# A change to a kernel

A Trainium2 kernel in Tile. Each change is traced through the code before it is run; then its result is given, and at the end why.

## The inputs

From the reference program:

~~~python
kernel_name = 'mk_conv_preact_d2_conv_nchw256_c8e142'
def setup_inputs(seed: int = 0):
    np.random.seed(seed)
    _w = jnp.asarray
    def _rec_inputs():
        import jax
        import jax.numpy as jnp
        _gk = jax.random.key(seed)
        x = -0.0003482 + 1 * jax.random.normal(jax.random.fold_in(_gk, 1), (8, 256, 96, 96), jnp.float32)
        return x
    x = _rec_inputs()
    def _L0_conv_setup():
        import jax, jax.numpy as jnp
        import numpy as np
        NUM_HEADS = 8
        EPS = 1e-12
        def pconv(x, w, b=None):
            y = jnp.einsum('bchw,oc->bohw', x, w)
            if b is not None:
                y = y + b[None, :, None, None]
            return y
        def l2_normalize_lastdim(z):
            n = jnp.sqrt(jnp.sum(jnp.real(z * jnp.conj(z)), axis=-1, keepdims=True))
            return z / jnp.maximum(n, EPS)
        key = jax.random.key(seed)
        ks = jax.random.split(key, 9)
        b, c, h, w = (8, 256, 96, 96)
        scale = 0.02
        x = jax.random.normal(ks[0], (b, c, h, w), dtype=jnp.float32)
        w1 = jax.random.normal(ks[1], (c, c), dtype=jnp.float32) * scale
        b1 = jax.random.normal(ks[2], (c,), dtype=jnp.float32) * scale
        w2 = jax.random.normal(ks[3], (c, c), dtype=jnp.float32) * scale
        b2 = jax.random.normal(ks[4], (c,), dtype=jnp.float32) * scale
        w3 = jax.random.normal(ks[5], (c, c), dtype=jnp.float32) * scale
        b3 = jax.random.normal(ks[6], (c,), dtype=jnp.float32) * scale
        w_out = jax.random.normal(ks[7], (c, c), dtype=jnp.float32) * scale
        temperature = jnp.ones((NUM_HEADS, 1, 1), dtype=jnp.float32)
        return {'x': x, 'w1': w1, 'b1': b1, 'w2': w2, 'b2': b2, 'w3': w3, 'b3': b3, 'w_out': w_out, 'temperature': temperature}
    _L0_conv_all = _L0_conv_setup()
    _L0_conv_in = {k: v for k, v in _L0_conv_all.items() if k in ('w1', 'b1', 'w2', 'b2', 'w3', 'b3', 'w_out', 'temperature', )}
    del _L0_conv_all
    def _L1_conv_setup():
        import jax, jax.numpy as jnp
        import numpy as np
        EPS = 1e-06
        key = jax.random.key(seed)
        ks = jax.random.split(key, 7)
        B, C, H, W = (8, 256, 128, 128)
        ratio = 8
        d = C // ratio
        x = jax.random.normal(ks[0], (B, C, H, W), dtype=jnp.float32)
        Wq = jax.random.normal(ks[1], (d, C), dtype=jnp.float32) * 0.05
        bq = jax.random.normal(ks[2], (d,), dtype=jnp.float32) * 0.05
        Wk = jax.random.normal(ks[3], (d, C), dtype=jnp.float32) * 0.05
        bk = jax.random.normal(ks[4], (d,), dtype=jnp.float32) * 0.05
        Wv = jax.random.normal(ks[5], (C, C), dtype=jnp.float32) * 0.05
        bv = jax.random.normal(ks[6], (C,), dtype=jnp.float32) * 0.05
        return {'x': x, 'Wq': Wq, 'bq': bq, 'Wk': Wk, 'bk': bk, 'Wv': Wv, 'bv': bv}
    _L1_conv_all = _L1_conv_setup()
    _L1_conv_in = {k: v for k, v in _L1_conv_all.items() if k in ('Wq', 'bq', 'Wk', 'bk', 'Wv', 'bv', )}
    del _L1_conv_all
    return {
        "x": x,
        "L0_conv_w1": _L0_conv_in["w1"],
        "L0_conv_b1": _L0_conv_in["b1"],
        "L0_conv_w2": _L0_conv_in["w2"],
        "L0_conv_b2": _L0_conv_in["b2"],
        "L0_conv_w3": _L0_conv_in["w3"],
        "L0_conv_b3": _L0_conv_in["b3"],
        "L0_conv_w_out": _L0_conv_in["w_out"],
        "L0_conv_temperature": _L0_conv_in["temperature"],
        "L1_conv_Wq": _L1_conv_in["Wq"],
        "L1_conv_bq": _L1_conv_in["bq"],
        "L1_conv_Wk": _L1_conv_in["Wk"],
        "L1_conv_bk": _L1_conv_in["bk"],
        "L1_conv_Wv": _L1_conv_in["Wv"],
        "L1_conv_bv": _L1_conv_in["bv"],
    }
~~~

## The kernel

This version passes the check below. Parts that the changes do not touch are left out, as marked.

~~~python
from contextlib import ExitStack
from math import pi, sin
import concourse.bass as bass
import concourse.tile as tile
from concourse import mybir
from concourse.masks import make_identity
from concourse._compat import with_exitstack
F32 = mybir.dt.float32
AF = mybir.ActivationFunctionType
ALU = mybir.AluOpType
AX = mybir.AxisListType
P = 128
KC = 2
HEAD = 32
D = 32
ROWS = 8
TR = 4
G = 4
NB8 = 8
NZ = 33
NH = 8
GN_EPS = 1e-5
NORM_EPS = 1e-12
KSUM_EPS = 1e-6
@with_exitstack
def two_layer_kernel(ctx: ExitStack, tc: tile.TileContext, x, w1t, b1, w2t, b2, w3, b3, wot, temp,
                     wqt, bq, wkt, bk, wvt, bv, gavg, gmat, tmat, out):
    nc = tc.nc
    B, C, H, W = x.shape
    HW = H * W
    NT = H // ROWS
    TW = ROWS * W
    CH = 384
    PR = CH // W
    NC = HW // CH
    NB = 4
    NS = NC // NB
    HB = W // 2
    AW = HW + 16
    LO = AW - 2 * NS * CH
    NG = H // 2 // G
    NQ = W // 32
    assert C == KC * P and H == W and TW == 2 * CH and NT == 2 * NS and NC == 2 * NT and W <= P and NG % 2 == 0 and TR == G
    assert C == 32 * NB8 and W == 32 * NQ and PR * W == CH and HB % PR == 0 and NG * 2 * G == H
    const = ctx.enter_context(tc.tile_pool(name="const", bufs=1))
    one = ctx.enter_context(tc.tile_pool(name="one", bufs=1))
    two = ctx.enter_context(tc.tile_pool(name="two", bufs=2))
    four = ctx.enter_context(tc.tile_pool(name="four", bufs=4))
    ring = ctx.enter_context(tc.tile_pool(name="ring", bufs=5))
    psum = ctx.enter_context(tc.tile_pool(name="psum", bufs=5, space=bass.MemoryType.PSUM))
    dram = ctx.enter_context(tc.tile_pool(name="dram", bufs=1, space=bass.MemoryType.DRAM))
    pacc = ctx.enter_context(tc.tile_pool(name="pacc", bufs=3, space=bass.MemoryType.PSUM))
    x_v = x.rearrange("b (k p) h w -> b p k (h w)", p=P)
    out_v = out.rearrange("b (k p) h w -> b p k (h w)", p=P)
    arenas = [const.tile([P, KC, AW], F32, name=f"arena{i}") for i in range(2)]
    def x_of(b):
        return arenas[b % 2]
    def y_of(b):
        return arenas[1 - b % 2]
    def acc_tile(name):
        return pacc.tile([P, 512], F32, tag="acc", name=name)
    def ring_tile(name):
        return ring.tile([P, 2 * NQ * (C + 2)], F32, tag="ring", name=name)
    def ps_tile(name):
        return psum.tile([P, 512], F32, tag="ps", name=name)
    def load_x(b, t):
        nc.sync.dma_start(out=x_of(b)[:, :, t * TW:(t + 1) * TW], in_=x_v[b, :, :, t * TW:(t + 1) * TW])
    SG = NB8 * 2 * W
    TO = 2 * SG + 4
    def staged(b, v, at=0):
        return x_of(b)[:, v % 2, at * SG:at * SG + SG + at]
    def turned(b):
        return [x_of(b)[:, c, TO:TO + 2 * NQ * C].rearrange("p (q r n) -> p q r n", q=NQ, r=2) for c in range(2)]
    def load_grouped(b, v):
        xs = x[b].rearrange("(c i) h w -> i c h w", i=32)
        if 2 * v == NG:
            m = H // 2
            f, g = (staged(b, v, i)[:, 0:C].rearrange("p (c w) -> p c w", c=NB8) for i in range(2))
            for q in range(NQ):
                s = slice(32 * q, 32 * q + 32)
                n = 32 if q else 31
                o = W + 1 - 32 * (q + 1)
# ... lines 83 to 86 left out
        for a in range(G):
            h, s = 2 * (G * v + a), slice(32 * a, 32 * a + 32)
            nc.sync.dma_start(out=f[s], in_=xs[:, :, h:h + 2].rearrange("p c r w -> p c (r w)"))
            if h:
# ... lines 91 to 96 left out
    ident = const.tile([P, P], F32, name="ident")
    make_identity(nc, ident)
    ones = const.tile([P, P], F32, name="ones")
    nc.vector.memset(ones, 1.0)
    mask4 = const.tile([P, D + 4], F32, name="mask4")
    nc.vector.memset(mask4, 0.0)
    gsel = const.tile([P, NZ, 4], F32, name="gsel")
    nc.vector.memset(gsel, 0.0)
    esel = const.tile([P, 4], F32, name="esel")
    nc.vector.memset(esel, 0.0)
    for j in range(4):
        s = slice(32 * j, 32 * j + 32)
        nc.vector.memset(mask4[s, 4 + j:5 + j], 1.0)
        nc.vector.memset(mask4[s, 12 + j:D + 4:4], 1.0)
        nc.vector.memset(esel[s, j:j + 1], 1.0 / HEAD)
    rep4 = const.tile([P, P], F32, name="rep4")
    sel8 = const.tile([P, 8 * D], F32, name="sel8")
    NX = 4
    WI = 15
    xT = const.tile([P, NX, 2, C + 2], F32, name="xT")
    gavg_sb = const.tile([P, P], F32, name="gavg_sb")
    gri = setup[:, 6 * W:6 * W + 2 * P]
    pw = const.tile([P, 1], F32, name="pw")
    nc.vector.memset(pw, 1.0)
    nc.vector.memset(pw[0:32], 0.5 ** 0.5)
    hw2 = const.tile([P, 1], F32, name="hw2")
    nc.vector.memset(hw2, -2.0 * HW)
    for m in range(KC):
        nc.vector.memset(hw2[32 * m:32 * m + 1], 2.0 * HW)
    epsb = const.tile([P, 1], F32, name="epsb")
    nc.vector.memset(epsb, GN_EPS)
    wo = const.tile([P, KC, C], F32, name="wo")
    wo_v = wot.rearrange("(n q) o -> q n o", q=HEAD)
    wkq0 = const.tile([P, KC, 2, D], F32, name="wkq0")
    b12 = const.tile([P, 2, P], F32, name="b12")
    b3col = const.tile([P, KC], F32, name="b3col")
    bkq4 = const.tile([P, 2], F32, name="bkq4")
    tcol = const.tile([P, KC], F32, name="tcol")
    def load_small():
        nc.gpsimd.memset(b12[0:64], 0.0)
        yield
        for c, v in enumerate((b1, b2)):
            for m in range(KC):
                nc.sync.dma_start(out=b12[32 * m:32 * m + 1, c, :], in_=v[m * P:(m + 1) * P].unsqueeze(0))
        yield
        for c, v in enumerate((bk, bq)):
            nc.sync.dma_start(out=bkq4[:, c:c + 1], in_=bass.AP(v.tensor, v.offset, [[0, 4], [1, 32], [1, 1]]))
        for k in range(KC):
            nc.sync.dma_start(out=tcol[:, k:k + 1], in_=bass.AP(temp.tensor, temp.offset + 4 * k, [[1, 4], [0, HEAD], [1, 1]]))
        yield
        for c, v in enumerate((wkt, wqt)):
            nc.sync.dma_start(out=wkq0[:, :, c, :], in_=v.rearrange("(k p) o -> p k o", p=P))
        nc.sync.dma_start(out=b3col, in_=b3.rearrange("(k p) -> p k", p=P))
        yield
        nc.sync.dma_start(out=wo[:, 0, :], in_=bass.AP(wot.tensor, wot.offset, [[C, 16], [HEAD * C, NH], [1, C]]))
        for j in range(16):
            nc.sync.dma_start(out=wo[NH * j:NH * j + NH, 1, :], in_=wo_v[HEAD - j if j else 16])
            if j % 4 == 3:
                yield
    csn = const.tile([P, 3, H], F32, name="csn")
    N = H // 2
# ... lines 158 to 163 left out
    rt = dram.tile([H, 2 * W], F32, name="rt")
    NP = NG
    RW = TR * (W + 2) + P - W
    rx = dram.tile([NP + 1, W, RW], F32, name="rx")
    xtd = dram.tile([2, NG // 2, P, 2 * NQ * C], F32, name="xtd")
    xtm = dram.tile([W, C], F32, name="xtm")
    def tables():
        pcs = ps_tile("pcs")
        for c in range(2):
            nc.tensor.matmul(pcs[0:H, c:c + 1], lhsT=csn[0:1, c, :], rhs=ones[0:1, 0:1], start=True, stop=True)
# ... lines 174 to 186 left out
        v = rt[0:N + 1, 1:]
        nc.sync.dma_start(out=rows[:, :, 1:W + 1], in_=bass.AP(v.tensor, v.offset, [[1, W], [2 * W, N + 1], [1, W]]))
        nc.scalar.copy(rows[:, :, 0:1], csn[0:W, 2, 0:N + 1].unsqueeze(2))
        nc.scalar.mul(rows[:, :, W + 1:W + 2], csn[0:W, 2, 0:N + 1].unsqueeze(2), -1.0)
        nc.scalar.copy(big[:, (N + 1) * (W + 2):], csn[0:W, 2, 0:P - W])
        yield
        for q in range(NQ):
            s = slice(32 * q, 32 * q + 32)
            v = big[s, 0:NP * TR * (W + 2)]
            src = bass.AP(v.tensor, v.offset, [list(v.ap[0]), [TR * (W + 2), NP], [1, RW]])
            nc.sync.dma_start(out=rx[0:NP].rearrange("i (j q) w -> q j i w", q=NQ)[q], in_=src)
        nc.sync.dma_start(out=rx[NP][:, 0:P + 2], in_=big[:, N * (W + 2):N * (W + 2) + P + 2])
# ... lines 199 to 201 left out
        for j in range(4):
# ... lines 203 to 205 left out
            nc.vector.tensor_copy(gsel[:, 32, j:j + 1], gri[:, o + 16:o + 17])
        nc.vector.reduce_sum(rep4[:, 0:D], ident.rearrange("p (j d) -> p d j", d=D), axis=AX.X)
        for j in range(1, 4):
            nc.vector.tensor_copy(rep4[:, 32 * j:32 * j + 32], rep4[:, 0:D])
        nc.vector.tensor_copy(sel8.rearrange("p (i d) -> p i d", d=D), rep4[:, 0:8].unsqueeze(2).to_broadcast([P, 8, D]))
        nc.vector.tensor_scalar_mul(csn[:, 0:2, N + 1:H], csn[:, 0:2, N + 1:H], -1.0)
        yield from load_small()
    def tm_tile(name):
        return four.tile([P, 2 * (C + 2)], F32, tag="tm", name=name)[0:W, 0:RW]
    def stats_chunk(st, b, c, k):
        nc.vector.bn_stats(out=st[:, k, c, :], in_=x_of(b)[:, k, c * CH:(c + 1) * CH])
    def new_stats(name):
        return one.tile([P, KC, NC, 6], F32, tag="st", name=name)
    def aggregate(mv, st, k):
        nc.vector.bn_aggr(out=mv[:, k, :], in_=st[:, k, :, :].rearrange("p n s -> p (n s)"))
    def group_norm(mv, name, first=2):
        yield first
        pm = ps_tile(f"gm_{name}")
        nc.tensor.matmul(pm[:, 0:KC], lhsT=gavg_sb, rhs=mv[:, :, 0], start=True, stop=True)
        pv = ps_tile(f"gv_{name}")
        nc.tensor.matmul(pv[:, 0:KC], lhsT=gavg_sb, rhs=mv[:, :, 1], start=True, stop=False)
        dm = two.tile([P, KC], F32, tag="dm", name=f"dm_{name}")
        nc.vector.tensor_sub(dm, mv[:, :, 0], pm[:, 0:KC])
        dv = two.tile([P, KC], F32, tag="dv", name=f"dv_{name}")
        nc.scalar.activation(dv, dm, AF.Square)
        nmean = two.tile([P, KC], F32, tag="nmean", name=f"nmean_{name}")
        nc.vector.tensor_scalar_mul(nmean, pm[:, 0:KC], -1.0)
        yield 1
        nc.tensor.matmul(pv[:, 0:KC], lhsT=gavg_sb, rhs=dv, start=False, stop=True)
        sd = two.tile([P, KC], F32, tag="sd", name=f"sd_{name}")
        nc.scalar.activation(sd, pv[:, 0:KC], AF.Sqrt, bias=epsb)
        rstd = two.tile([P, KC], F32, tag="rstd", name=f"rstd_{name}")
        nc.vector.reciprocal(rstd, sd)
        return nmean, rstd, dm
    s0 = {}
    R2 = 0.5 ** 0.5
    def finish(stage):
        for _ in stage:
            pass
    held = {}
    def release(key):
        if next(held.get(key, iter(())), None) is None:
            held.pop(key, None)
# ... lines 249 to 252 left out
    def place(u):
        own, k, o = places[u]
        return (x_of(0) if own else y_of(0))[0:W, k, o:o + 2 * N2]
    def first_loads():
        nc.sync.dma_start(out=t0[:, 0:2 * W], in_=tmat[0, :, W:3 * W])
        x0 = x_of(0)
        def load(lo, hi):
            nc.sync.dma_start(out=x0[:, :, lo * W:hi * W], in_=x_v[0, :, :, lo * W:hi * W])
        for lo, hi in ((0, 4), (H - 4, H), (4, 8), (H - 8, H - 4), (8, 16), (H - 16, H - 8)):
            load(lo, hi)
        yield
        load(16, 24)
        yield
        for lo in (H - 24, 24, H - 32):
            load(lo, lo + 8)
        yield
        for t in range(4, NT // 2):
# ... lines 270 to 272 left out
    def first_sums():
        b = 0
        x0 = x_of(0)
        acc = [acc_tile(f"acc{c}_{b}") for c in range(2)]
        CB = C + 2
        NU = H // 4
        eos, gs = {}, {}
        xr = x0[:, :, 0:HW].rearrange("p k (h w) -> p k h w", w=W)
        def mirrored(u):
            nr = 2 if u < NU else 1
            g = two.tile([P, CH], F32, tag="v16", name=f"g_{b}_{u}")[:, 0:KC * nr * W].rearrange("p (k r w) -> p k r w", k=KC, r=nr)
            h = H - 2 * u
            parts = [(g, xr[:, :, h:h - nr:-1])] if u else [(g[:, :, r:r + 1], xr[:, :, (H - r) % H:(H - r) % H + 1]) for r in range(nr)]
            for to, v in parts:
                nc.scalar.copy(to[:, :, :, 1:W], v[:, :, :, W - 1:0:-1])
                nc.scalar.copy(to[:, :, :, 0:1], v[:, :, :, 0:1])
            return g
        def turn(u):
# ... lines 291 to 295 left out
            for c in range(2):
                pt = ps_tile(f"x_{b}_{u}_{c}")
                for r in range(nr):
                    for k in range(KC):
                        v = g[:, k, r, :] if c else xr[:, k, 2 * u + r, :]
                        nc.tensor.transpose(pt[0:W, r * C + k * P:r * C + (k + 1) * P], v, ident)
                copy = nc.vector.tensor_copy if c else nc.scalar.copy
                copy(t[:, c * N2:c * N2 + nr * C], pt[0:W, 0:nr * C])
        def pair(u):
            nr = 2 if u < NU else 1
            eo = ring_tile(f"eo_{b}_{u}")[0:W, 0:2 * nr * CB].rearrange("p (q c n) -> p q c n", q=nr, c=2)
            f, g = (place(u)[:, c * N2:c * N2 + nr * C].rearrange("p (r n) -> p r n", r=nr) for c in range(2))
            e, o = (eo[:, :, c, 1:C + 1] for c in range(2))
            nc.gpsimd.memset(eo[:, :, :, 0:CB:CB - 1], 1.0 if u < NU else R2)
            if u in (0, NU):
                nc.gpsimd.memset(eo[:, 0, :, 0:CB:CB - 1], R2)
                nc.vector.tensor_scalar_mul(o[:, 0], g[:, 0], R2)
                nc.vector.scalar_tensor_tensor(e[:, 0], in0=f[:, 0], scalar=R2, in1=o[:, 0], op0=ALU.mult, op1=ALU.add)
                nc.vector.scalar_tensor_tensor(o[:, 0], in0=f[:, 0], scalar=R2, in1=o[:, 0], op0=ALU.mult, op1=ALU.subtract)
                e, o, f, g = (v[:, 1:] for v in (e, o, f, g))
            if u < NU:
                nc.gpsimd.tensor_add(e, f, g)
                nc.vector.tensor_sub(o, f, g)
            eos[u] = eo
        gs[0] = mirrored(0)
        turn(0)
        turn(1)
        pair(0)
        yield
        for u in range(NU + 1):
            if u + 2 <= NU:
                turn(u + 2)
            if u < NU:
                pair(u + 1)
            eo = eos.pop(u)
            for q in range(2 if u < NU else 1):
                products(acc, eo, q, W, u == 0 and q == 0, u == NU)
            yield
        s0[b] = acc, weights(b)
    def weights(b):
        wl = ring_tile(f"wl_{b}")[:, 0:6 * C].rearrange("p (k o) -> p k o", k=KC)
        for o, v in enumerate((w1t, w2t, w3)):
            nc.sync.dma_start(out=wl[:, :, o * C:(o + 1) * C], in_=v.rearrange("(k p) o -> p k o", p=P))
        return wl
    def products(acc, eo, q, np_, first, last):
        for c in range(2):
            for m in range(KC):
                nc.tensor.matmul(acc[c][:, m * (C + 1):m * (C + 1) + C + 1 - m * P],
                                 lhsT=eo[0:np_, q, c, 1 + m * P:1 + (m + 1) * P],
                                 rhs=eo[0:np_, q, c, m * (P + 1):C + 1 + m], start=(first and m == 0), stop=last,
                                 skip_group_check=True)
    def pair_sums(b):
        ready = {}
        def prepare(key, step):
            if key in (("turn", 10), ("pair", 10), ("turn", 11), ("turn", 12)):
                held[key] = step()
            else:
                finish(step())
        def make(u):
            ready[u] = pair(u)
            yield
        acc = [acc_tile(f"acc{c}_{b}") for c in range(2)]
        CB = C + 2
        wrap = two.tile([P, 2 * NB8], F32, tag="wrap", name=f"wrap_{b}")
        def turn_blocks(u):
            v, r = divmod(u, 2)
            t = turned(b)
            if u == NG:
                f, g = (staged(b, v, i)[0:W, 0:C].rearrange("p (c w) -> p c w", c=NB8) for i in range(2))
                nc.vector.tensor_copy(g[0:32, :, 31:32], f[0:32, :, 0:1])
                for i, src in enumerate((f, g[:, :, ::-1])):
                    nc.vector.transpose(out=t[i][0:W, 0, 0].rearrange("p (c i) -> p c i", c=NB8), in_=src)
                nc.sync.dma_start(out=xtm, in_=t[0][0:W, 0, 0])
                return
            f = staged(b, v, 0).rearrange("p (c r w) -> p c r w", c=NB8, r=2)
            if r == 0:
                g = staged(b, v, 1)
                nc.vector.tensor_copy(wrap, g[:, 0:SG:W])
                nc.vector.tensor_copy(g[:, W:SG + 1:W], wrap)
            o = SG + (1 - r) * W + 1
            g = x_of(b)[:, v % 2, o:o + SG].rearrange("p (c n) -> p c n", c=NB8)[:, :, W - 1::-1]
            for i, src in enumerate((f[:, :, r], g)):
                nc.vector.transpose(out=t[i][:, :, r].rearrange("p q (c i) -> p q c i", c=NB8),
                                    in_=src.rearrange("p c (q w) -> p q c w", q=NQ))
# ... lines 380 to 385 left out
        def pair(u):
            eo = ring_tile(f"eo_{b}_{u}").rearrange("p (q c n) -> p q c n", q=NQ, c=2)
            nq, np_ = (NQ, P) if u < NG else (1, W)
            ft, gt = (t[0:np_, 0:nq, u % 2] for t in turned(b))
            e, o = (eo[0:np_, 0:nq, c, 1:C + 1] for c in range(2))
            (nc.gpsimd if u < NG else nc.vector).memset(eo[0:np_, 0:nq, :, 0:CB:CB - 1], 1.0 if u < NG else R2)
            if u == 0:
                nc.gpsimd.memset(eo[0:32, 0:nq, :, 0:CB:CB - 1], R2)
            if u in (0, NG):
                w = R2 if u else pw
                if u:
                    nc.scalar.activation(o, gt, AF.Copy, scale=w)
                else:
                    nc.vector.tensor_scalar_mul(o, gt, w)
                nc.vector.scalar_tensor_tensor(e, in0=ft, scalar=w, in1=o, op0=ALU.mult, op1=ALU.add)
                nc.vector.scalar_tensor_tensor(o, in0=ft, scalar=w, in1=o, op0=ALU.mult, op1=ALU.subtract)
            else:
                nc.gpsimd.tensor_add(e, ft, gt)
                (nc.gpsimd if b and u % 2 else nc.vector).tensor_sub(o, ft, gt)
            return eo, nq, np_
        finish(turn_blocks(0))
        finish(make(0))
        finish(turn_blocks(1))
        if b:
            finish(make(1))
        yield
        for u in range(NG + 1):
            eo, nq, np_ = ready.pop(u)
            for q in range(nq):
                if q == 0 and u < NG and u + 1 not in ready:
                    prepare(("pair", u + 1), lambda u=u: make(u + 1))
                if q == 1 and u + 2 <= NG:
                    prepare(("turn", u + 2), lambda u=u: turn_blocks(u + 2))
                if (u, q) == (NG - 1, 1):
                    wl = weights(b)
                products(acc, eo, q, np_, u == 0 and q == 0, u == NG)
                yield
        s0[b] = acc, wl
    y0 = {}
    m0 = {}
    def attention(b):
        acc, wl = s0.pop(b)
        w12, w3n = wl[:, :, 0:2 * C], wl[:, :, 2 * C:3 * C]
        scr = [ring_tile(f"scr{i}_{b}") for i in range(3)]
        CW = 3 * P
        odd = scr[2][:, 4 * C:4 * C + CW]
        nc.scalar.copy(odd, acc[1][:, 1:CW + 1])
        mv = two.tile([P, KC, 2], F32, tag="mv", name=f"mv_a{b}")
        nc.vector.tensor_scalar_mul(mv[:, :, 0], acc[0][:, 0:CW + 2:CW + 1], 1.0 / HW)
        cov = scr[2][:, 0:4 * C].rearrange("p (c n) -> p c n", c=2)
        nc.vector.tensor_add(cov[:, 0, 0:CW], acc[0][:, 1:CW + 1], odd)
        yield 2
        dg = scr[1][:, 6 * P:8 * P].rearrange("p (k n) -> p k n", k=KC)
        nc.vector.tensor_mul(dg, cov[:, 0, 0:4 * P].rearrange("p (k n) -> p k n", k=KC)[:, :, 0:P],
                             ident.unsqueeze(1).to_broadcast([P, KC, P]))
        ss = two.tile([P, KC, 2], F32, tag="ss", name=f"ss_{b}")
        nc.vector.reduce_sum(ss[:, :, 0], dg, axis=AX.X)
        yield 1
        nc.vector.tensor_sub(cov[:, 1, 0:CW], acc[0][:, 1:CW + 1], odd)
        at = scr[1][:, 6 * P:6 * P + KC * (NZ + 3) * NH].rearrange("p (m n h) -> p m n h", m=KC, h=NH)
        nc.gpsimd.memset(at, 0.0)
        nc.vector.tensor_mul(ss[:, :, 1], mv[:, :, 0], mv[:, :, 0])
        nc.vector.scalar_tensor_tensor(mv[:, :, 1], in0=ss[:, :, 0], scalar=0.5 / HW, in1=ss[:, :, 1],
                                       op0=ALU.mult, op1=ALU.subtract)
        nc.vector.tensor_scalar_max(mv[:, :, 1], mv[:, :, 1], 0.0)
        nmean, rstd, dm = yield from group_norm(mv, f"a{b}", 3)
        dmm = two.tile([P, KC, 2], F32, tag="dmm", name=f"dmm_{b}")
        for c, v in enumerate((dm, mv[:, :, 0])):
            nc.vector.tensor_mul(dmm[:, :, c], v, rstd)
        yield 4
        pb = ps_tile(f"qkm_{b}")
        for k in range(KC):
            for m in range(KC):
                nc.tensor.matmul(pb[32 * m:32 * m + 2, 0:2 * P], lhsT=dmm[:, k, :],
                                 rhs=w12[:, k, :].rearrange("p (c n) -> p c n", c=2)[:, :, m * P:(m + 1) * P],
                                 start=(k == 0), stop=(k == KC - 1), skip_group_check=True)
        yield 1
        qkm = [scr[1][32 * m:32 * m + 2, 0:6 * P].rearrange("p (i c n) -> p i c n", i=3, c=2) for m in range(KC)]
        for m in range(KC):
            nc.vector.tensor_add(qkm[m][:, 0], b12[32 * m:32 * m + 2],
                                 pb[32 * m:32 * m + 2, 0:2 * P].rearrange("p (c n) -> p c n", c=2))
        yield 1
        for m in range(KC):
            nc.scalar.activation(qkm[m][:, 1], qkm[m][:, 0], AF.Copy, scale=hw2[32 * m:32 * m + 2])
            nc.vector.scalar_tensor_tensor(qkm[m][:, 2], in0=qkm[m][:, 0], scalar=hw2[32 * m:32 * m + 2], in1=qkm[m][:, 0],
                                           op0=ALU.mult, op1=ALU.mult)
        yield 1
        pt = ps_tile(f"covT_{b}")
        nc.tensor.transpose(pt[:, 0:P], cov[:, 1, P:2 * P], ident)
        nc.scalar.activation(cov[:, 1, CW:CW + P], pt[:, 0:P], AF.Copy, scale=rstd[:, 1:2])
        nc.vector.tensor_scalar_mul(cov[:, 0, 0:P], cov[:, 0, 0:P], rstd[:, 0:1])
        nc.vector.tensor_scalar(cov[:, 0, P:2 * P], cov[:, 0, P:2 * P], scalar1=rstd[:, 0:1], scalar2=2.0,
                                op0=ALU.mult, op1=ALU.mult)
        nc.vector.tensor_scalar_mul(cov[:, 0, 2 * P:CW], cov[:, 0, 2 * P:CW], rstd[:, 1:2])
        def block(c, k, m):
            i = (0, 1, 3, 2)[2 * k + m] * P
            return cov[:, c, i:i + P]
        yield 3
        prod = scr[0][:, 0:4 * C].rearrange("p (k n) -> p k n", k=KC)
        for m in range(KC):
            pv = ps_tile(f"cw_{b}_{m}")
            for k in range(m + 1):
                nc.tensor.matmul(pv, lhsT=block(0, k, m), rhs=w12[:, k, :], start=(k == 0), stop=(k == m))
            nc.vector.scalar_tensor_tensor(prod[:, m, :], in0=pv, scalar=rstd[:, m:m + 1], in1=w12[:, m, :],
                                           op0=ALU.mult, op1=ALU.mult)
            r = slice(32 * m, 32 * m + 2)
            part = prod[r, 0, :].rearrange("p (c n) -> p c n", c=2)[:, :, m * P:(m + 1) * P]
            nc.vector.tensor_add(part, part, qkm[m][:, 2])
            v = cov[:, 1, 0:C] if m == 0 else cov[:, 1, C:CW]
            nc.scalar.activation(v, v, AF.Copy, scale=rstd[:, m:m + 1])
            yield 1
        pu = ps_tile(f"cw2_{b}")
        for m in range(KC):
            for k in range(KC):
                nc.tensor.matmul(pu[:, m * C:(m + 1) * C], lhsT=block(1, k, m), rhs=w12[:, k, C:2 * C],
                                 start=(k == 0), stop=(k == KC - 1))
        cw2 = scr[2][:, 4 * C:6 * C].rearrange("p (k n) -> p k n", k=KC)
        for m in range(KC):
            nc.scalar.activation(cw2[:, m, :], pu[:, m * C:(m + 1) * C], AF.Copy, scale=rstd[:, m:m + 1])
        yield 2
        lg = [acc_tile(f"lg{m}_{b}")[:, 0:P] for m in range(KC)]
        for m in range(KC):
            r = slice(m * P, (m + 1) * P)
            for k in range(KC):
                nc.tensor.matmul(lg[m], lhsT=w12[:, k, r], rhs=cw2[:, k, r], start=(k == 0), stop=False)
            nc.tensor.matmul(lg[m], lhsT=qkm[m][:, 1, 0], rhs=qkm[m][:, 0, 1], start=False, stop=True)
            yield 1
        pk = ps_tile(f"ssk_{b}")
        for k in range(KC):
            nc.tensor.matmul(pk[:, 0:C], lhsT=ones, rhs=prod[:, k, C:2 * C], start=(k == 0), stop=(k == KC - 1))
        rk = scr[0][:, 4 * C:5 * C]
        nc.scalar.activation(rk, pk[:, 0:C], AF.Sqrt, scale=0.5 * HW)
        nc.vector.tensor_scalar_max(rk, rk, NORM_EPS)
        nc.vector.reciprocal(rk, rk)
        yield 1
        pq = ps_tile(f"ssq_{b}")
        for m in range(KC):
            r = slice(m * P, (m + 1) * P)
            for k in range(KC):
                nc.tensor.matmul(pq[:, m:m + 1], lhsT=prod[:, k, r], rhs=ones[:, 0:1], start=(k == 0), stop=(k == KC - 1))
        rq = one.tile([P, KC], F32, tag="rq", name=f"rq_{b}")
        nc.scalar.activation(rq, pq[:, 0:KC], AF.Sqrt, scale=0.5 * HW)
        nc.vector.tensor_scalar_max(rq, rq, NORM_EPS)
        nc.vector.reciprocal(rq, rq)
        nc.vector.scalar_tensor_tensor(rq, in0=rq, scalar=0.5 * HW, in1=tcol, op0=ALU.mult, op1=ALU.mult)
        yield 3
        ls = two.tile([P, KC, HEAD], F32, tag="l", name=f"l_{b}")
        for m in range(KC):
            for j in range(4):
                s = slice(32 * j, 32 * j + 32)
                nc.vector.tensor_mul(ls[s, m], lg[m][s, s], rk[s, m * P + 32 * j:m * P + 32 * j + 32])
        nc.vector.tensor_mul(ls, ls, rq.unsqueeze(2).to_broadcast([P, KC, HEAD]))
        nmax = two.tile([P, KC], F32, tag="nmax", name=f"nmax_{b}")
        nc.vector.reduce_max(nmax, ls, axis=AX.X, negate=True)
        yield 1
        ssum = two.tile([P, KC], F32, tag="ssum", name=f"ssum_{b}")
# ... lines 542 to 544 left out
        nc.vector.reciprocal(ssum, ssum)
        sbd = scr[0][:, 5 * C:6 * C].rearrange("p (m n) -> p m n", m=KC)
        nc.gpsimd.memset(sbd, 0.0)
        for j in range(4):
            s = slice(32 * j, 32 * j + 32)
            nc.vector.tensor_mul(sbd[s, :, s], ls[s], ssum[s].unsqueeze(2).to_broadcast([HEAD, KC, HEAD]))
        yield 4
        pa = ps_tile(f"at_{b}").rearrange("p (m n) -> p m n", m=KC)
        for m in range(KC):
            nc.tensor.matmul(pa[:, m, 0:4 * NZ], lhsT=sbd[:, m], rhs=gsel.rearrange("p n h -> p (n h)"), start=(m == 0), stop=True,
# ... lines 555 to 559 left out
        MZ = (NZ + 3) * NH
        mz = one.tile([P, KC, MZ], F32, tag="wbig", name=f"mz_{b}")
        nc.gpsimd.memset(mz[:, :, NZ * NH:MZ], 0.0)
        for k in range(KC):
            pm = ps_tile(f"mz_{b}_{k}")
            for m in range(KC):
                nc.tensor.matmul(pm[:, 0:NZ * NH], lhsT=w3n[:, m, k * P:(k + 1) * P],
                                 rhs=at[:, m, 0:NZ].rearrange("p n h -> p (n h)"), start=(m == 0), stop=(m == KC - 1))
            nc.vector.tensor_scalar_mul(mz[:, k, 0:NZ * NH], pm[:, 0:NZ * NH], rstd[:, k:k + 1])
            yield 1
        m0[b] = mz, nmean, at
    def b3_part(b):
        pg = ps_tile(f"b3_{b}")
        mz, nmean, at = m0.pop(b)
        atf = at.rearrange("p m n h -> p m (n h)")
        for c in range(3):
            for j, r in enumerate(blocks(c)):
                for k in range(KC):
                    nc.tensor.matmul(pg[r, c:c + 1], lhsT=columns(atf, k, c, j), rhs=b3col[:, k:k + 1],
                                     start=(c == 0 and k == 0), stop=(k == KC - 1), skip_group_check=True)
        beta = one.tile([P, 3], F32, tag="beta", name=f"beta_{b}")
        nc.vector.tensor_copy(beta, pg[:, 0:3])
        m0[b] = mz, nmean, beta
    def columns(t, k, c, j):
        return t[:, k, c * P:(c + 1) * P] if c < 2 else t[:, k, 2 * P:2 * P + 32]
    def blocks(c):
        return [slice(0, P)] if c < 2 else [slice(32 * j, 32 * j + 32) for j in range(4)]
    y1 = {}
    def rotate(b):
        y = y_of(b)[:, :, 0:HW].rearrange("p k (f h w) -> p k f h w", f=2, w=HB)
        ys = new_stats(f"ys_{b}").rearrange("p k n s -> p k (n s)")
        y1[b] = ys
        def load_r(i):
            tm = tm_tile(f"tm_{b}_{i}")
            o = (TR if i < NP else 1) * (W + 2) + P - W
            v = rx[i][:, 0:o]
            if b == 0 and i < NP:
                v = v.rearrange("(j q) w -> q j w", q=NQ)
            nc.sync.dma_start(out=tm[:, 0:o], in_=v)
            return tm
        order = [(c, h, h // TR) for h in range(0, N, 2) for c in range(2)] + [(0, N, NP)]
        area = x_of(b)
        slots = [area[0:W, k, o + 4 * C * i:o + 4 * C * (i + 1)].rearrange("p (c m) -> p c m", c=2)
                 for k, o, n in ((0, LO, 3), (1, LO, 3), (0, LO + 12 * C, 1)) for i in range(n)]
        assert LO + 16 * C <= AW and LO + 12 * C <= LO + NS * CH + 2 * CH
        xts, tms = {}, {}
        at_ = [0]
        def fetch():
# ... lines 608 to 611 left out
            h = 2 * i
            if h // TR not in tms:
                tms[h // TR] = load_r(h // TR)
            if b == 0:
# ... lines 616 to 623 left out
        def step(i):
            c, h, piece = order[i]
            tm, xt = tms[piece], xts[i // 2][:, c].rearrange("p (r n) -> p r n", r=2)
            rows = [0] if (c, h) in ((1, 0), (0, N)) else [0, 1]
            pu = (acc_tile if b and 3 <= i < 16 else ps_tile)(f"y_{b}_{c}_{h}")
            t = h % TR
            for r in rows:
# ... lines 631 to 638 left out
            v = src[:, :, :, 0:W] if c else src[:, :, :, W:0:-1]
            copy = (nc.scalar.copy, nc.vector.tensor_copy)[i % 2]
            copy(y[:, :, :, g:g + nr, :], v.rearrange("p k r (f w) -> p k f r w", f=2))
            copy(ys[:, :, g:g + nr], src[:, :, :, W if c else 0])
        def steps():
            for i in range(len(order)):
                while at_[0] < min(i // 2 + len(slots) - 1, len(order) // 2 + 1):
                    fetch()
                step(i)
                yield
        return fetch, steps()
    st1s, kxt = {}, {}
    def images(b):
        mz, nmean, beta = m0.pop(b)
        x, y = x_of(b), y_of(b)
        ys = y1.pop(b)[:, :, 0:H + 1]
        yz = y[:, :, 0:HW].rearrange("p k (f h w) -> p k f h w", f=2, w=HB)
        pg = ps_tile(f"zs_{b}")
        for c in range(3):
            for j, r in enumerate(blocks(c)):
                for k in range(KC):
                    nc.tensor.matmul(pg[r, c * (H + 1):(c + 1) * (H + 1)], lhsT=columns(mz, k, c, j), rhs=ys[:, k, :],
                                          start=(c == 0 and k == 0), stop=(k == KC - 1), skip_group_check=True)
        nc.vector.tensor_add(beta.unsqueeze(2), beta.unsqueeze(2),
                             pg[:, 0:3 * (H + 1)].rearrange("p (c h) -> p c h", c=3)[:, :, H:H + 1])
        sg = [xT[:, 1, 1, 0:H], xT[:, 1, 1, H:2 * H], xT[:, 2, 0, 0:H]]
        for c in range(3):
            nc.vector.scalar_tensor_tensor(sg[c], in0=csn[:, 1, :], scalar=beta[:, c:c + 1],
                                           in1=pg[:, c * (H + 1):c * (H + 1) + H], op0=ALU.mult, op1=ALU.add)
        tab = [xT[:, 0, c, 0:2 * H].rearrange("p (t h) -> p t h", t=2) for c in range(2)]
        tab16 = xT[:, 1, 0, 0:H]
        for i, (c, o, op) in enumerate(((0, 1, ALU.add), (0, 1, ALU.subtract), (1, 0, ALU.subtract), (1, 0, ALU.add))):
            nc.vector.scalar_tensor_tensor(tab[i // 2][:, i % 2, :], in0=csn[:, 0, :], scalar=beta[:, c:c + 1], in1=sg[o],
                                           op0=ALU.mult, op1=op)
        nc.vector.tensor_scalar_mul(tab16, csn[:, 0, :], beta[:, 2:3])
        nc.vector.tensor_mul(sg[2], sg[2], sg[2])
        kxt[b] = [four.tile([P, 2 * (C + 2)], F32, tag="tm", name=f"xt{i}_{b}")[:, 0:2 * (C + 2)].rearrange(
# ... lines 676 to 679 left out
        mv = two.tile([P, KC, 2], F32, tag="mv", name=f"mv_b{b}")
        def apply(out, k, c, j, i):
            f, o = divmod(PR * i, HB)
            nc.tensor.matmul(out[:, 0:CH].rearrange("p (h q) -> p h q", q=PR), lhsT=columns(mz, k, c, j),
                             rhs=yz[:, k, f, :, o:o + PR], start=(k == 0), stop=(k == KC - 1), skip_group_check=True)
        def project(i, e):
            n = slice(i * CH, (i + 1) * CH)
            for m in range(KC):
                po = (ps_tile if m and b + 1 < B and i >= WI - 1 else acc_tile)(f"po_{b}_{i}_{m}")
                for k in range(KC):
                    nc.tensor.matmul(po[:, 0:CH], lhsT=wo[:, k, m * P:(m + 1) * P], rhs=e[:, k, :],
                                     start=(k == 0), stop=(k == KC - 1))
                nc.vector.tensor_add(x[:, m, n], x[:, m, n], po[:, 0:CH])
                if i == NC - 1:
                    stats_chunk(st1, b, i, m)
                    aggregate(mv, st1, m)
            if i < NC - 1:
                for m in range(KC):
                    stats_chunk(st1, b, i, m)
        pending = []
        for i in range(NC):
            if i % 8 == 0:
                v16 = []
                p16 = [ps_tile(f"z16_{b}_{i + t}") for t in (0, 4)]
                for t in range(2):
                    for k in range(KC):
                        for j, r in enumerate(blocks(2)):
                            apply(p16[t][r], k, 2, j, i + 4 * t + j)
                for t in range(2):
                    v = two.tile([P, CH], F32, tag="v16", name=f"v16_{b}_{i + 4 * t}")
# ... lines 710 to 714 left out
                    v16.append(v)
            if i % 2 == 0 and 3 + i // 2 < NT:
                for t in range(0 if i == 0 else 3 + i // 2, 4 + i // 2):
                    load_x(b, t)
            if b + 1 < B and i in (12, 13):
                load_grouped(b + 1, i - 12)
            e = ring_tile(f"e_{b}_{i}")[:, 0:4 * CH].rearrange("p (t n) -> p t n", t=4)
            for c in range(2):
                pz = ps_tile(f"z_{b}_{i}_{c}")
                for k in range(KC):
                    apply(pz, k, c, 0, i)
# ... lines 726 to 738 left out
        for p in pending:
            yield 1
            project(*p)
        st1s[b] = mv
    l1 = {}
    def layer1(b):
        mv = st1s.pop(b)
        own = ring_tile(f"own_{b}")
        bvs = own[:, C + 4:2 * C + 4]
        nc.sync.dma_start(out=bvs, in_=bv.partition_broadcast(P))
        nmean, rstd, _ = yield from group_norm(mv, f"b{b}")
        wkq = one.tile([P, KC, 2, D], F32, tag="wkq", name=f"wkq_{b}")
        wvs = one.tile([P, KC, C], F32, tag="wbig", name=f"wvs_{b}")
        nc.sync.dma_start(out=wvs, in_=wvt.rearrange("(k p) o -> p k o", p=P))
        for k in range(KC):
            nc.scalar.activation(wkq[:, k], wkq0[:, k], AF.Copy, scale=rstd[:, k:k + 1])
        warm = one.tile([P, 1], F32, tag="warm", name=f"warm_{b}")
        nc.scalar.activation(warm, epsb, AF.Exp)
        yield 1
        pb = ps_tile(f"l1b_{b}")
        for c in range(2):
            for k in range(KC):
                for j in range(NB):
                    nc.tensor.matmul(pb[32 * j:32 * j + 32, c:c + 1], lhsT=wkq[:, k, c], rhs=nmean[:, k:k + 1],
                                     start=(k == 0), stop=(k == KC - 1))
        bkqs = one.tile([P, 2], F32, tag="bkqs", name=f"bkqs_{b}")
        nc.vector.tensor_add(bkqs, bkq4, pb[:, 0:2])
        x = x_of(b)
        def columns_of(s, j):
            return (s, 2 * NS - 1 - s, 2 * NS + s, NC - 1 - s)[j] * CH
        ex = y_of(b)[:, :, LO:LO + NS * CH]
        def kq(c, s):
            k, i = ((s // 2, s % 2) if s < 4 else (0, s - 2)) if c == 0 else ((1, s + 2) if s < 4 else (0, s))
            o = LO + NS * CH + i * CH
            return y_of(b)[:, k, o:o + CH]
        def rest(c, s):
            e = ex[:, c, s * CH:(s + 1) * CH]
            u = two.tile([P, CH], F32, tag="v16", name=f"spu_{b}_{c}_{s}")
            nc.vector.tensor_scalar(u, e, scalar1=-1.0, scalar2=-1.0, op0=ALU.mult, op1=ALU.add)
            nc.vector.scalar_tensor_tensor(u, in0=u, scalar=1.0, in1=e, op0=ALU.add, op1=ALU.add)
            return u
# ... lines 780 to 801 left out
        def log(c, s):
            e = ex[:, c, s * CH:(s + 1) * CH]
            nc.scalar.activation(e, e, AF.Ln, bias=ones[:, 0:1])
        def close(c, s):
            nc.vector.tensor_add(kq(c, s), kq(c, s), ex[:, c, s * CH:(s + 1) * CH])
        kx = acc_tile(f"kx_{b}")
        def add_kx(i, xt, kT):
            for j in range(NB):
                nc.tensor.matmul(kx[32 * j:32 * j + 32, 0:C + 1], lhsT=kT[:, 32 * j:32 * j + 32],
                                 rhs=xt[j // 2][:, j % 2, 0:C + 1], start=(i == 0), stop=(i == NS * CH // P - 1))
# ... lines 812 to 872 left out
        ksum = one.tile([P, 1], F32, tag="ksum", name=f"ksum_{b}")
        nc.vector.tensor_copy(ksum, pt[:, C:C + 1])
        kse = one.tile([P, 1], F32, tag="kse", name=f"kse_{b}")
# ... lines 876 to 888 left out
        rec = two.tile([P, CH], F32, tag="v16", name=f"rec_{b}")
# ... lines 890 to 897 left out
    def weave(stage, other):
        due = 0
        for n in stage:
            due += n
            while due >= 1:
                next(other, None)
                due -= 1
    def output(b, x, kq, rec, am, columns_of, fetch=None, sums=None, mixed=None):
        def select(s, pd, half=2):
            t, g = divmod(s, 4)
            n = slice(CH // 2 if half == 1 else 0, CH if half else CH // 2)
            nc.tensor.matmul(pd[:, n], lhsT=sel8[32 * g:32 * g + 32, t * P:(t + 1) * P], rhs=rec[32 * g:32 * g + 32, n],
                             start=True, stop=True, skip_group_check=True)
            return pd
        alone = b + 1 == B
        def qn(s):
            return kq(1, s) if alone or s < 2 else xT[:, s - 2].rearrange("p c n -> p (c n)")[:, 0:CH]
        def normalize(s, pd):
            nc.vector.tensor_mul(qn(s), kq(1, s), pd[:, 0:CH])
# ... lines 917 to 935 left out
        for s in range(NS):
            for m in range(KC):
# ... lines 938 to 943 left out
                for j in range(NB):
# ... lines 945 to 947 left out
                    else:
                        t = two.tile([P, CH], F32, tag="v16", name=f"po_{b}_{s}_{m}_{j}")
# ... lines 950 to 967 left out
    def mix(b, chain, turns):
        for n in chain:
            for _ in range(n):
                next(turns, None)
                yield
        nc.vector.tensor_copy(y1[b][:, :, H:H + 1], m0[b][1].unsqueeze(2))
        for _ in turns:
            yield
        b3_part(b)
    E = mybir.EngineType
    with tc.manual_schedule(engines={E.PE, E.DVE, E.Pool, E.SP, E.Activation}):
        sums, loads, parts = first_sums(), first_loads(), tables()
# ... lines 980 to 1004 left out
_OUT = ((8, 256, 96, 96), 'float32')
def kernel(x, L0_conv_w1, L0_conv_b1, L0_conv_w2, L0_conv_b2, L0_conv_w3, L0_conv_b3, L0_conv_w_out,
# ... lines 1007 to 1012 left out
    def t(a):
        return _np.ascontiguousarray(_np.asarray(a).T)
# ... lines 1015 to 1035 left out
    for name, a in ins:
        a = _np.ascontiguousarray(a)
        arrays[f"in_{name}_dram"] = a
        args.append(nc.dram_tensor(f"in_{name}_dram", a.shape, _mybir.dt.from_np(a.dtype),
                                   kind="ExternalInput").ap())
    shape, dtype = _OUT
    args.append(nc.dram_tensor("out_0_dram", shape, _mybir.dt.from_np(_np.dtype(dtype)),
# ... lines 1043 to 1048 left out
~~~

## The check

Each version is built for the chip and then run in the instruction-level simulator with its race detector on. The run must end, and the outputs must be finite and agree with the reference within bounds. A version can fail by a data race, a semaphore race, a deadlock, NaN or inf, wrong values, a read of memory that it has not written, or a refusal by the build. The simulator fills memory that was never written with NaN and refuses most reads of bytes that still belong to an earlier tile. Tile gives a tile its slot at its first write; tiles of one tag take their slots in the order in which the code first writes them, while other ready work may be reordered; a deadlock over slots is found when the kernel is built.

## Change 1, to the kernel above

~~~diff
--- before.py
+++ after.py
@@ -10,6 +10,7 @@
 ALU = mybir.AluOpType
 AX = mybir.AxisListType
 P = 128
+HP = 64
 KC = 2
 HEAD = 32
 D = 32
@@ -339,10 +340,19 @@
         return wl
     def products(acc, eo, q, np_, first, last):
         for c in range(2):
-            for m in range(KC):
-                nc.tensor.matmul(acc[c][:, m * (C + 1):m * (C + 1) + C + 1 - m * P],
-                                 lhsT=eo[0:np_, q, c, 1 + m * P:1 + (m + 1) * P],
-                                 rhs=eo[0:np_, q, c, m * (P + 1):C + 1 + m], start=(first and m == 0), stop=last,
+            v = eo[0:np_, q, c]
+            for m in range(4):
+                if m == 3:
+                    to, of = C + 2, bass.AP(v.tensor, v.offset, [list(v.ap[0]), [C - HP + 1, 2], [1, HP + 1]])
+                    n = 2 * (HP + 1)
+                else:
+                    to, n = ((0, 3 * HP + 1), (HP + 1, 3 * HP + 1), (C + 3, P + 1))[m] if not first else ((0, C + 2), (0, C + 2), (C + 2, P + 2))[m]
+                    lo = to - (m // 2) * (P + 2)
+                    of = v[:, lo:lo + n]
+                o = acc[c][m % 2 * HP:m % 2 * HP + HP, to:to + n]
+                if m == 3:
+                    o = o.rearrange("p (f n) -> p f n", f=2)
+                nc.tensor.matmul(o, lhsT=v[:, 1 + m * HP:1 + (m + 1) * HP], rhs=of, start=(first and m < 2), stop=last,
                                  skip_group_check=True)
     def pair_sums(b):
         ready = {}
@@ -427,16 +437,21 @@
         acc, wl = s0.pop(b)
         w12, w3n = wl[:, :, 0:2 * C], wl[:, :, 2 * C:3 * C]
         scr = [ring_tile(f"scr{i}_{b}") for i in range(3)]
-        CW = 3 * P
-        odd = scr[2][:, 4 * C:4 * C + CW]
+        KB = C + 2
+        CW = KB + P
+        odd = scr[2][:, 4 * KB:4 * KB + CW]
         nc.scalar.copy(odd, acc[1][:, 1:CW + 1])
         mv = two.tile([P, KC, 2], F32, tag="mv", name=f"mv_a{b}")
-        nc.vector.tensor_scalar_mul(mv[:, :, 0], acc[0][:, 0:CW + 2:CW + 1], 1.0 / HW)
-        cov = scr[2][:, 0:4 * C].rearrange("p (c n) -> p c n", c=2)
+        for i in range(2):
+            h = slice(HP * i, HP * i + HP)
+            o = (C + 1) * i
+            nc.vector.tensor_scalar_mul(mv[h, 0:1, 0], acc[0][h, o:o + 1], 1.0 / HW)
+        nc.vector.tensor_scalar_mul(mv[:, 1:2, 0], acc[0][:, CW + 1:CW + 2], 1.0 / HW)
+        cov = scr[2][:, 0:4 * KB].rearrange("p (c n) -> p c n", c=2)
         nc.vector.tensor_add(cov[:, 0, 0:CW], acc[0][:, 1:CW + 1], odd)
         yield 2
         dg = scr[1][:, 6 * P:8 * P].rearrange("p (k n) -> p k n", k=KC)
-        nc.vector.tensor_mul(dg, cov[:, 0, 0:4 * P].rearrange("p (k n) -> p k n", k=KC)[:, :, 0:P],
+        nc.vector.tensor_mul(dg, cov[:, 0].rearrange("p (k n) -> p k n", k=KC)[:, :, 0:P],
                              ident.unsqueeze(1).to_broadcast([P, KC, P]))
         ss = two.tile([P, KC, 2], F32, tag="ss", name=f"ss_{b}")
         nc.vector.reduce_sum(ss[:, :, 0], dg, axis=AX.X)
@@ -448,7 +463,14 @@
         nc.vector.scalar_tensor_tensor(mv[:, :, 1], in0=ss[:, :, 0], scalar=0.5 / HW, in1=ss[:, :, 1],
                                        op0=ALU.mult, op1=ALU.subtract)
         nc.vector.tensor_scalar_max(mv[:, :, 1], mv[:, :, 1], 0.0)
-        nmean, rstd, dm = yield from group_norm(mv, f"a{b}", 3)
+        yield 1
+        pf = ps_tile(f"cf_{b}")[:, 0:6 * HP].rearrange("p (c i n) -> p c i n", c=2, n=HP)
+        for c in range(2):
+            for i, (h, o) in enumerate(((0, 0), (0, KB), (HP, KB))):
+                nc.tensor.transpose(pf[:, c, i], cov[h:h + HP, c, o:o + P], ident[h:h + HP, h:h + HP])
+        nc.scalar.copy(cov[HP:P].rearrange("p c (k n) -> p c k n", k=KC)[:, :, :, 0:HP], pf[HP:P, :, 0:2])
+        nc.vector.tensor_copy(cov[0:HP, :, 3 * HP:4 * HP], pf[0:HP, :, 2])
+        nmean, rstd, dm = yield from group_norm(mv, f"a{b}", 2)
         dmm = two.tile([P, KC, 2], F32, tag="dmm", name=f"dmm_{b}")
         for c, v in enumerate((dm, mv[:, :, 0])):
             nc.vector.tensor_mul(dmm[:, :, c], v, rstd)
@@ -476,9 +498,9 @@
         nc.vector.tensor_scalar_mul(cov[:, 0, 0:P], cov[:, 0, 0:P], rstd[:, 0:1])
         nc.vector.tensor_scalar(cov[:, 0, P:2 * P], cov[:, 0, P:2 * P], scalar1=rstd[:, 0:1], scalar2=2.0,
                                 op0=ALU.mult, op1=ALU.mult)
-        nc.vector.tensor_scalar_mul(cov[:, 0, 2 * P:CW], cov[:, 0, 2 * P:CW], rstd[:, 1:2])
+        nc.vector.tensor_scalar_mul(cov[:, 0, KB:CW], cov[:, 0, KB:CW], rstd[:, 1:2])
         def block(c, k, m):
-            i = (0, 1, 3, 2)[2 * k + m] * P
+            i = (0, P, CW, KB)[2 * k + m]
             return cov[:, c, i:i + P]
         yield 3
         prod = scr[0][:, 0:4 * C].rearrange("p (k n) -> p k n", k=KC)
@@ -491,7 +513,7 @@
             r = slice(32 * m, 32 * m + 2)
             part = prod[r, 0, :].rearrange("p (c n) -> p c n", c=2)[:, :, m * P:(m + 1) * P]
             nc.vector.tensor_add(part, part, qkm[m][:, 2])
-            v = cov[:, 1, 0:C] if m == 0 else cov[:, 1, C:CW]
+            v = cov[:, 1, 0:C] if m == 0 else cov[:, 1, KB:CW]
             nc.scalar.activation(v, v, AF.Copy, scale=rstd[:, m:m + 1])
             yield 1
         pu = ps_tile(f"cw2_{b}")
@@ -499,7 +521,7 @@
             for k in range(KC):
                 nc.tensor.matmul(pu[:, m * C:(m + 1) * C], lhsT=block(1, k, m), rhs=w12[:, k, C:2 * C],
                                  start=(k == 0), stop=(k == KC - 1))
-        cw2 = scr[2][:, 4 * C:6 * C].rearrange("p (k n) -> p k n", k=KC)
+        cw2 = scr[2][:, 4 * KB:4 * KB + 2 * C].rearrange("p (k n) -> p k n", k=KC)
         for m in range(KC):
             nc.scalar.activation(cw2[:, m, :], pu[:, m * C:(m + 1) * C], AF.Copy, scale=rstd[:, m:m + 1])
         yield 2
~~~

### Trace

1. The hunks, in order.
- `HP = 64`: a new constant.
- `products`: four matmuls per `c` with 64 stationary columns each, written to partition halves `m % 2 * HP` of `acc[c]` (tag "acc", PSUM), with new columns and `start=(first and m < 2)`.
- `attention` head: `KB = 258`, `CW = 386`; `odd`, `cov` and the `mv` reads move within `scr[2]` and `acc[0]`.
- `dg`: blocks of `cov[:, 0]` taken at stride 258.
- New PSUM tile `pf` (tag "ps"), six PE transposes, one ScalarE copy and one VectorE copy into `cov`; the yields change.
- `cov` scaling, `block`, `v` and `cw2` offsets follow `KB` and `CW`.

2. Do the `products` operands stay in bounds? `v` has 258 columns: ones at 0 and 257, channel j at column j+1.
- First trip: m=0 and m=1 use `to=0, n=258, lo=0`, writing columns 0:258 on partitions 0:64 and 64:128. m=2 uses `to=258, n=130, lo=258-130=128`, so `v[:,128:258]` goes to columns 258:388.
- Later trips: m=0 writes 0:193 from `v[0:193]`. m=1 writes 65:258 from `v[65:258]`. m=2 has `to=259, n=129, lo=129`, reads `v[129:258]` and writes 259:388.
- m=3 on every trip: step `C - HP + 1 = 193`, runs `v[0:65]` and `v[193:258]`, output 258:388 on partitions 64:128.
The highest column is 387 of 512 and the highest read is 257, so all fit.

3. Do the accumulate flags hold? The Trainium skill, "PSUM — Partial Sum Buffer", states that a start matmul clears the written-bits of the whole bank on the quadrants it writes, and that a later matmul overwrites where a bit is clear. m=0 clears quadrants 0 and 1, m=1 clears quadrants 2 and 3. The first m=2 and m=3 find columns 258:388 clear and overwrite. No later matmul has `start`, so all later trips add. Columns 193:258 of partitions 0:64 keep only the first trip's partial sum: written, finite, incomplete.

4. Are the channel sums read from complete columns? `mv[0:64, 0]` reads column 0, which m=0 accumulates from the ones column on every trip. `mv[64:128, 0]` reads column 257, the last of m=1's 65:258, also ones. `mv[:, 1]` reads column `CW + 1 = 387`: m=2 and m=3 both end on `v[257]`. All three are full sums.

5. Which parts of `cov` are incomplete? `cov` column j is `acc` column j+1, and 1:387 is written on all partitions by the first trip, so `odd` and both tensor ops read written bytes.
- Rows 0:64: columns 0:192 complete, 192:256 partial; columns 258:386 are channels 128:192 against 128:256, complete.
- Rows 64:128: columns 64:256 complete, 0:64 partial; `acc` columns 259:323 hold channels 192:256 against 0:64, so `cov` 258:322 carries the wrong block; 322:386 is the diagonal block.
The diagonals used by `dg` lie in complete blocks, and the finite extras are multiplied by zeros of `ident`. `scr[2]` holds 1548 columns; `odd` ends at 1418, and `cw2` ends at 1032+512 = 1544.

6. Do the transposes fetch the right repairs? For each `c`:
- i=0: `cov[0:64, c, 0:128]`; output rows 64:128 are channels 64:128 against 0:64, copied to `cov[64:128, c, 0:64]`.
- i=1: `cov[0:64, c, 258:386]`; output rows 64:128 are channels 192:256 against 128:192, copied to columns 258:322.
- i=2: `cov[64:128, c, 258:386]`; output rows 0:64 are channels 0:64 against 192:256, copied to `cov[0:64, :, 192:256]`.
These fill the three gaps of step 5 by symmetry, so the arithmetic agrees with the old layout. The shapes match too: [64, 128] in, [128, 64] out, identity slice 64 by 64.

7. Which row tile does each transpose use? The Trainium skill, "TensorE: Matmul & The Clock Gate", states that the row position follows the start partition of the SBUF operands, that a transpose is a matmul, and that matmuls in different row groups run concurrently. i=0 and i=1 read `cov[0:64]` and `ident[0:64, 0:64]`: rows 0 to 63. i=2 reads `cov[64:128]` and `ident[64:128, 64:128]`: rows 64 to 127. The sequence on PE is rows 0, 0, 64, 0, 0, 64.

8. Where do they land? `pf` is columns 0:384 of one `ps_tile`, a single 2 KiB bank. Each output `pf[:, c, i]` spans all 128 partitions, so all four quadrants: c=0 at columns 0:64, 64:128, 128:192, c=1 at 192:256, 256:320, 320:384. The Trainium skill, "PSUM — Partial Sum Buffer", states that different row tiles cannot access one bank at the same time, that software has to synchronise them, and that such a pair raises a collision. Does anything separate i=1 from i=2? The two are adjacent in the loop with no yield and no other instruction between them, they read different partitions of `cov` and write disjoint columns, so no data dependency joins them. Tile gives two TensorE writes queue order only, which does not cover different row tiles. The pairs (c=0, i=1 then i=2), (c=0 i=2, then c=1 i=0) and (c=1, i=1 then i=2) are therefore unordered writes to one bank and quadrant. The first occurs in `attention(0)`: a PSUM bank conflict.

9. Does `products` meet the same rule earlier? All four matmuls read `v` from partition 0 over `np_` rows, one row tile. They differ in column tile, with disjoint output partitions, which may share a bank. No conflict arises there.

10. The two copies out of `pf`. ScalarE reads partitions 64:128 and VectorE reads 0:64, different quadrants, and Tile serialises two engines on one bank of a tile. Each has a single PSUM input and an fp32 SBUF output on the same partitions. Every byte read was written by a transpose.

11. Slots and yields. `pf` takes one of five "ps" slots and is released after the two copies; `gm` and `gv` follow. The yield total stays 3 (1 plus 2). The interleaved users in `step`, `fetch` and the schedule lines are left out, and no slot cycle shows in the printed lines.

12. Remaining offsets. `block` gives 0, 128, 386, 258; `cov[:, 1, 386:514]` is written by the `covT` copy and fits in 516. `cov[:, 1, KB:CW]` is the k=1 diagonal block, scaled after the repairs by data dependency on `rstd` and `cov`.

13. Weighing. Bounds, accumulate bits, written bytes and values close in steps 2 to 6 and 12. The one open fault is step 8: back-to-back transposes from row tiles 0 and 64 into the same bank of `pf`, present in every batch and ordered by nothing printed. The forecast is a data race in the form of a PSUM bank conflict at the first `cf_0` transposes; a refusal of the same pair at build time is the second possibility.

Verdict before the run: it fails with a data race (chance of passing: 17 in 100).

### Result

The version failed with a data race.

~~~text
PsumBankConflict: PSUM bank conflict (core 0): PE WRITE(cf_0_1279) and the earlier PE WRITE(cf_0_1279) both use PSUM bank 3, partitions 0-31, and nothing orders them: the earlier instruction is PE instruction #650 and engine PE is only synchronized with PE instructions through #632. PSUM collision: two Tensor Engine matmuls from different row tiles (stationary operands at SBUF partitions 0 and 64, tiling mode 64x128) write the same PSUM bank quadrant (partitions 0-127 and 0-127) without ordering. The PE array runs different row tiles of one tiling mode concurrently; on trn2 this is NRT error 1004 (PSUM_COLLISION) at 4 or more fp32 columns per matmul and silently wrong sums at 1-2 columns.
Prior Instruction I-1281 :  PE Matmult out=[dt.float32@cf_0_1279_set+64:[[512, 128], [1, 64]]] in=[dt.float32@ident_80_set:[[128, 64], [1, 64]], dt.float32@scr2_0_1234_set+258:[[1548, 64], [1, 128]]] start_tensor_calc=True stop_tensor_calc=True is_transpose=True tile_size=(64, 128) tile_position=(0, 0) 
Current Instruction I-1282 :  PE Matmult out=[dt.float32@cf_0_1279_set+128:[[512, 128], [1, 64]]] in=[dt.float32@ident_80_set+8256:[[128, 64], [1, 64]], dt.float32@scr2_0_1234_set+99330:[[1548, 64], [1, 128]]] start_tensor_calc=True stop_tensor_calc=True is_transpose=True tile_size=(64, 128) tile_position=(64, 0) 
~~~

## Trying a fix

Step 8 already found this fault. I-1281 is the `i=1` transpose at tile position (0, 0) and I-1282 the `i=2` transpose at (64, 0); both write `cf_0` in bank 3. Transposes of all 128 rows keep one row tile, one bank and one slot.

~~~diff
--- before.py
+++ after.py
@@ -465,10 +465,10 @@
         nc.vector.tensor_scalar_max(mv[:, :, 1], mv[:, :, 1], 0.0)
         yield 1
-        pf = ps_tile(f"cf_{b}")[:, 0:6 * HP].rearrange("p (c i n) -> p c i n", c=2, n=HP)
+        pf = ps_tile(f"cf_{b}").rearrange("p (c i n) -> p c i n", c=2, n=P)
         for c in range(2):
-            for i, (h, o) in enumerate(((0, 0), (0, KB), (HP, KB))):
-                nc.tensor.transpose(pf[:, c, i], cov[h:h + HP, c, o:o + P], ident[h:h + HP, h:h + HP])
-        nc.scalar.copy(cov[HP:P].rearrange("p c (k n) -> p c k n", k=KC)[:, :, :, 0:HP], pf[HP:P, :, 0:2])
-        nc.vector.tensor_copy(cov[0:HP, :, 3 * HP:4 * HP], pf[0:HP, :, 2])
+            for i, o in enumerate((0, KB)):
+                nc.tensor.transpose(pf[:, c, i], cov[:, c, o:o + P], ident)
+        nc.scalar.copy(cov[HP:P].rearrange("p c (k n) -> p c k n", k=KC)[:, :, :, 0:HP], pf[HP:P, :, :, 0:HP])
+        nc.vector.tensor_copy(cov[0:HP, :, 3 * HP:4 * HP], pf[0:HP, :, 1, HP:P])
         nmean, rstd, dm = yield from group_norm(mv, f"a{b}", 2)
         dmm = two.tile([P, KC, 2], F32, tag="dmm", name=f"dmm_{b}")
~~~

Four full transposes start at partition 0, so queue order suffices. Their outputs fill 4 * 128 = 512 columns, exactly one bank, and the slot count stays the same. The additional source cells are written and finite, and the copies pick the same three blocks, the third now from columns 64:128 of the second transpose. The remaining risk is a later fault in values or in the interleaved schedule that the first failure hid; the printed offsets suggest neither. Chance of passing: 87 in 100.

The patched version passed the check.

The run confirms that four full transposes from one row tile may share a bank in queue order, and that the repaired blocks of `cov` agree with the reference; the patched version was not run on a chip. The patch cures the fault without an added wait. It gives up the 64-row transposes and the possible overlap of two row tiles, and fills the whole bank. `products` needs no such change.

## Why change 1 failed

The Trainium skill, "PSUM — Partial Sum Buffer", gives the rule: different row tiles may not write one PSUM bank at once, and software must keep them apart. Before the change `attention` had no such transposes, since `products` filled these blocks of `cov` itself, and its `covT` transpose reads all 128 rows.

A chip would be harmed too (not run): the same page reports error 1004 at four or more fp32 columns per matmul, and these write 64.

The trace in hindsight. The forecast was right. Steps 7 and 8 decided it: they derived the row tiles 0, 0, 64 from the operands' start partitions and named (c=0, i=1 then i=2) as the first unordered pair, which is the pair reported. One clause of step 9 is too wide: m=0 and m=2 share partitions 0:64, and m=1 and m=3 share 64:128, so those two pairs do not differ in column tile; its conclusion stands because all four use one row tile. The run settles step 13's doubt: the build accepted the pair and the simulator reported it. Step 11 rested on left-out schedule lines; the build found no slot cycle. The patched version keeps `products`, the `cov` offsets and the three repaired blocks per `c`, and its pass supports steps 2 to 5, 9 and 12, and the blocks named in step 6, in the simulator.

To carry over. When a change adds TensorE matmuls or transposes whose SBUF operands start at different partitions, such as 0 and 64, list the PSUM bank and quadrants each one writes. Where two from different row tiles of one tiling mode write the same bank and quadrant, they need separate PSUM tiles, a wait or an explicit drain, since disjoint columns and PE queue order do not protect them; where the operands allow it, reading all rows from one start partition removes the second row tile.
